# A change to a kernel

A Trainium2 kernel in raw Bass. Each change is traced through the code before it is run; then its result is given, and at the end why.

## The inputs

From the reference program:

~~~python
kernel_name = 'mk_vit_tower_d1_tok_img768_r4_ab8a28'
~~~

The reference program's inputs, by name, type and shape:

~~~text
x: float32 [64, 3, 128, 128]
L0_tok_patch_w: float32 [192, 3, 16, 16]
L0_tok_patch_b: float32 [192]
L0_tok_ln_g: float32 [192]
L0_tok_ln_b: float32 [192]
L0_tok_qkv_w: float32 [192, 576]
L0_tok_qkv_b: float32 [576]
L0_tok_proj_w: float32 [192, 192]
L0_tok_proj_b: float32 [192]
L0_tok_ff1_w: float32 [192, 768]
L0_tok_ff1_b: float32 [768]
L0_tok_ff2_w: float32 [768, 192]
L0_tok_ff2_b: float32 [192]
L0_attn_in_proj_weight: float32 [576, 192]
L0_attn_in_proj_bias: float32 [576]
L0_attn_logit_scale: float32 [12, 1, 1]
L0_attn_head_scale: float32 [12, 1, 1]
L0_attn_out_w: float32 [192, 192]
L0_attn_out_b: float32 [192]
L0_ffn_wq: float32 [192, 192]
L0_ffn_bq: float32 [192]
L0_ffn_wk: float32 [192, 192]
L0_ffn_bk: float32 [192]
L0_ffn_wv: float32 [192, 192]
L0_ffn_bv: float32 [192]
L0_ffn_wo: float32 [192, 192]
L0_ffn_bo: float32 [192]
L0_ffn_ln1_g: float32 [192]
L0_ffn_ln1_b: float32 [192]
L0_ffn_ln2_g: float32 [192]
L0_ffn_ln2_b: float32 [192]
L0_ffn_fc1_w: float32 [768, 192]
L0_ffn_fc1_b: float32 [768]
L0_ffn_fc2_w: float32 [192, 768]
L0_ffn_fc2_b: float32 [192]
L0_ffn_r_ln_g: float32 [192]
L0_ffn_r_ln_b: float32 [192]
L0_ffn_r_in_w: float32 [128, 192]
L0_ffn_r_in_b: float32 [128]
L0_ffn_r_o1_w: float32 [128, 256]
L0_ffn_r_o1_b: float32 [128]
L0_ffn_r_o2_w: float32 [64, 128]
L0_ffn_r_o2_b: float32 [64]
L0_ffn_r_o3_w: float32 [4, 64]
L0_ffn_r_o3_b: float32 [4]
L0_ffn_lra_down: float32 [3, 64, 192]
L0_ffn_lra_up: float32 [3, 192, 64]
~~~

## The kernel

This version passes the check below. Parts that the changes do not touch are left out, as marked.

~~~python
from contextlib import ExitStack
import numpy as np
# ... lines 3 to 8 stand in the diff
AX = mybir.AxisListType.X
IMAGES, SEQ, DIM, HEADS, MLP = 64, 64, 192, 12, 768
PATCH, CHANNELS = 16, 3
FEATS = CHANNELS * PATCH * PATCH
P = 128
HALF = DIM // 2
HD = DIM // HEADS
HH = HEADS // 2
TOKENS = IMAGES * SEQ
GROUP = 512
TILES = GROUP // P
GROUPS = TOKENS // GROUP
KP = FEATS // P
KM = MLP // P
PART = 256
PARTS = TOKENS // PART
UNITS = 2 * TOKENS // P
UPP = 2 * PART // P
UPG = 8
RHD, RH2, BITS = 128, 64, 2
RANK3 = 192
ROW = DIM + 8
# ... lines 31 to 36 stand in the diff
        body(i, lambda lag, i=i: 0 <= i - lag < turns)
    with engine.Fori(lags + 1, turns) as i:
        body(i, lambda lag: True)
    for i in range(turns, turns + lags):
        body(i, lambda lag, i=i: 0 <= i - lag < turns)
def sweep_pairs(engine, turns, lags, body):
# ... lines 43 to 49 left out
def wait(engine, sem, value):
    if isinstance(value, int) and value <= 0:
        return
    engine.wait_ge(sem, value)
def waits(engine, *pairs):
    values = [v for _, v in pairs]
    for v in values:
        if not isinstance(v, int):
            engine.compute_val(v)
    for (sem, _), value in zip(pairs, values):
        wait(engine, sem, value)
class Memory:
    def __init__(self, nc, ctx, phase):
        self.nc, self.ctx, self.phase, self.held = nc, ctx, phase, []
        ctx.callback(self.clear)
# ... lines 65 to 72 stand in the diff
        self.held.append(self.nc.alloc_semaphore(f"{self.phase}_{name}"))
        return self.held[-1]
    def sems(self, name, n):
        return [self.sem(f"{name}{i}") for i in range(n)]
def load_weights(nc, mem, w, ins):
    done = {k: mem.sem(f"loaded_{k}") for k in ("patch", "ff", "tok", "cos", "ffn")}
    counts = dict.fromkeys(done, 0)
    plan = {k: [] for k in done}
    def take(which, dst, src):
        plan[which].append((dst, src))
        counts[which] += 16
    def chunked(which, name, key, rows, chunks, cols, bias=None):
        w[name] = mem.sb(name, [rows + (bias is not None), chunks, cols])
# ... lines 86 to 91 left out
    def spread(which, name, key, cols):
        w[name] = mem.sb(name, [P, cols])
        take(which, w[name][:, :], ins[key].rearrange("(a n) -> a n", a=1).to_broadcast([P, cols]))
    def plain(which, name, key, rows, cols):
        w[name] = mem.sb(name, [rows, cols])
# ... lines 97 to 103 left out
    chunked("ff", "ff1", "tok_ff1_w", HALF, 2, MLP, "tok_ff1_b")
    chunked("ff", "ff2", "tok_ff2_w", P, KM, DIM)
    column("ff", "ff2_col", "tok_ff2_b", HALF, 2)
    spread("ff", "ff2_b", "tok_ff2_b", DIM)
# ... lines 108 to 114 left out
    chunked("ffn", "r_in_raw", "r_in_w", HALF, 2, RHD)
    chunked("ffn", "ffn_qkv_raw", "ffn_qkv_w", HALF, 2, 3 * DIM)
    chunked("ffn", "fc1_raw", "fc1_w", HALF, 2, MLP)
# ... lines 118 to 120 left out
    chunked("ffn", "r_o1", "r_o1_w", RHD, 2, RHD)
    column("ffn", "r_o1_b", "ffn_r_o1_b", RHD, 1)
    plain("ffn", "r_o2", "r_o2_w", RHD, RH2)
# ... lines 124 to 131 left out
    w["fold_bias"] = mem.sb("fold_bias", [1, RHD + 3 * DIM + MLP])
    for at, key, n in ((0, "ffn_r_in_b", RHD), (RHD, "ffn_qkv_b", 3 * DIM), (RHD + 3 * DIM, "ffn_fc1_b", MLP)):
        take("ffn", w["fold_bias"][0:1, at:at + n], ins[key].rearrange("(a n) -> a n", a=1))
    w["done"], w["counts"], w["plan"] = done, counts, plan
def start_loads(engine, w, which):
    for dst, src in w["plan"][which]:
        engine.dma_start(dst, src).then_inc(w["done"][which], 16)
def layer(pe, out, lhs, rhs):
# ... lines 140 to 145 stand in the diff
    return slice(n * size, (n + 1) * size)
def patch_phase(nc, w, patches, x1_dram, y_dram):
    with ExitStack() as ctx:
        mem = Memory(nc, ctx, "patch")
        raw = mem.sb("raw", [P, 2, KP, GROUP])
        xr = mem.sb("xr", [P, TILES, DIM])
        stats = mem.sb("stats", [P, TILES, 6])
        mv = mem.sb("mv", [P, TILES, 2])
        vare = mem.sb("vare", [P, TILES])
        power = mem.sb("power", [P, TILES])
        rstd = mem.sb("rstd", [P, TILES])
        posb = mem.sb("posb", [P, DIM])
# ... lines 158 to 164 stand in the diff
        ps_t = [mem.ps(f"ps_t{i}") for i in range(2)]
        ps_h = [mem.ps(f"ps_h{i}") for i in range(2)]
        ps_y = [mem.ps(f"ps_y{i}") for i in range(2)]
        raw_loaded = mem.sems("raw_loaded", 2)
        const_set = mem.sem("const_set")
        posb_set = mem.sem("posb_set")
        patched = mem.sem("patched")
        evacuated = mem.sem("evacuated")
        counted = mem.sem("counted")
        measured = mem.sem("measured")
        varied = mem.sem("varied")
        rooted = mem.sem("rooted")
        normed = mem.sem("normed")
# ... lines 178 to 183 stand in the diff
        y_summed = mem.sem("y_summed")
        y_ready = mem.sem("y_ready")
        x1_stored = mem.sem("x1_stored")
        y_stored = mem.sem("y_stored")
        with nc.Block() as block:
            @block.sync
            def _(sp):
                start_loads(sp, w, "patch")
                sp.dma_start(raw[:, 0, :, :], patches[0]).then_inc(raw_loaded[0], 16)
                start_loads(sp, w, "ff")
                def turn(i, par, active):
                    if active(0) and not (isinstance(i, int) and i == 0):
                        wait(sp, patched, TILES * (i - 1))
                        sp.dma_start(raw[:, par, :, :], patches[i]).then_inc(raw_loaded[par], 16)
                    if isinstance(i, int) and i == 1:
# ... lines 199 to 207 left out
            def _(pe):
                pe.wait_ge(w["done"]["patch"], w["counts"]["patch"])
                pe.wait_ge(const_set, 2)
                def turn(i, par, active):
                    if active(1):
                        wait(pe, placed, TILES * i)
                        for c in range(2):
                            wait(pe, xt_ready, 2 * (i - 2) + c + 1 if not (isinstance(i, int) and i < 2) else 0)
                            for t in range(TILES):
                                last = pe.transpose(ps_t[c][0:HALF, span(t, P)], x1[:, t, span(c, HALF)], w["ident"][:, :])
                            last.then_inc(turned, 1)
                    if active(0):
                        wait(pe, raw_loaded[par], 16 * (i // 2 + 1) if isinstance(i, int) else 8 * (i - par) + 16)
                        for t in range(TILES):
                            wait(pe, evacuated, TILES * i + t - 1)
                            layer(pe, ps_patch[t % 2][:, 0:DIM],
                                  [raw[:, par, k, span(t, P)] for k in range(KP)],
# ... lines 225 to 235 stand in the diff
                                if m == 0:
                                    wait(pe, gelued, KM * (i - 1) + k + 1)
                                last = pe.matmul(ps_y[m][0:HALF, :], w["ff2"][:, k, span(m, HALF)], hT[:, k, :],
                                                 start=(k == 0), stop=(k == KM - 1))
                            last.then_inc(y_summed, 1)
                sweep_pairs(pe, GROUPS, 1, turn)
            @block.scalar
            def _(act):
                act.wait_ge(w["done"]["ff"], w["counts"]["ff"])
                def turn(i, par, active):
                    if active(1):
                        for k in range(KM):
                            wait(act, hidden, KM * (i - 1) + k + 1)
                            act.activation(hT[:, k, :], ps_h[k % 2][:, :], ACT.Gelu_apprx_tanh).then_inc(gelued, 1)
# ... lines 250 to 255 left out
                        for a in range(2):
                            act.dma_start(y_dram[2 * (i - 1) + a], yT[:, :, span(a, PART)]).then_inc(y_stored, 16)
                sweep_pairs(act, GROUPS, 1, turn)
            @block.gpsimd
            def _(pool):
                pool.memset(power[:, :], -0.5).then_inc(const_set, 1)
                pool.wait_ge(w["done"]["patch"], w["counts"]["patch"])
                pool.tensor_tensor(posb[:, :], w["ln_b"][:, :], w["pe"][:, :], ALU.add).then_inc(posb_set, 1)
                pool.wait_ge(const_set, 2)
# ... lines 265 to 272 left out
                        wait(pool, x1_stored, 16 * i)
                        wait(pool, turned, 2 * i)
                        for t in range(TILES):
                            wait(pool, gained, TILES * i + t + 1)
                            pool.tensor_tensor(x1[:, t, :], xg[:, t, :], posb[:, :], ALU.add).then_inc(placed, 1)
# ... lines 278 to 291 stand in the diff
                            dve.tensor_tensor(xr[:, t, :], ps_patch[t % 2][:, 0:DIM], w["patch_b"][:, :], ALU.add).then_inc(evacuated, 1)
                            wait(dve, evacuated, TILES * i + t + 1)
                            dve.bn_stats(stats[:, t, :], xr[:, t, :]).then_inc(counted, 1)
                            dve.drain()
                            dve.bn_aggr(mv[:, t, :], stats[:, t, :]).then_inc(measured, 1)
                        wait(dve, measured, TILES * i + TILES)
                        dve.tensor_scalar(vare[:, :], mv[:, :, 1], EPS, None, ALU.add).then_inc(varied, 1)
                        wait(dve, rooted, i + 1)
                        wait(dve, gained, TILES * i)
# ... lines 301 to 306 stand in the diff
    qkv_w = w[{"tok": "tok_qkv", "cos": "cos_qkv", "ffn": "ffn_qkv"}[kind]]
    proj_w = w[{"tok": "tok_proj", "cos": "cos_proj", "ffn": "ffn_proj"}[kind]]
    loaded = w["done"][kind], w["counts"][kind]
    L_S, L_V, L_VCOPY = (9, 6, 8) if cos else (4, 5, 5)
    L_SUM, L_T, L_PV = L_S + 1, L_S + 3, L_S + 4
    L_PROJ = L_PV + 1
# ... lines 313 to 316 left out
    with ExitStack() as ctx:
        mem = Memory(nc, ctx, kind)
        xT = mem.sb("xT", [HALF + 1, 2, 2, PART])
# ... lines 320 to 356 left out
        const_set = mem.sem("const_set")
# ... lines 358 to 406 left out
        with nc.Block() as block:
            @block.sync
            def _(sp):
                def load(j, par):
                    wait(sp, v_mm, j - 1)
                    sp.dma_start(xT[0:HALF, par, :, :], x_src(j)).then_inc(x_loaded[par], 16)
# ... lines 413 to 419 left out
                sp.wait_ge(const_set, 5)
                def step(i, u, active):
                    lag, at = (7, 0) if cos else (0, 1)
                    j, par, _, r = part(i, u, lag)
                    if active(lag) and r == at:
                        waits(sp, (qk_ready if cos else k_ready, 2 * j + 2 if cos else j + 1), (scored, UPP * (j - 1)))
                        for h in range(HH):
                            rows = span(h, HD)
                            sp.dma_start(kmask[rows, par, :, h, :], qkT[rows, par, 2:4, :]).then_inc(kmask_loaded[par], 16)
                    if not cos:
                        j, par, _, r = part(i, u, L_PROJ + 1)
                        if active(L_PROJ + 1) and r == UPP - 1:
                            wait(sp, out_ready, 2 * (j + 1))
                            sp.dma_start(out_dram[j], outb[:, par, :, :]).then_inc(stored[par], 16)
                            if not (isinstance(j, int) and j + 2 >= PARTS):
                                load_res(j + 2, par)
                    j, par, _, r = part(i, u, L_V)
                    if active(L_V) and r == 0 and not (isinstance(j, int) and j + 2 >= PARTS):
# ... lines 438 to 443 left out
            def _(pe):
                pe.wait_ge(*loaded)
                pe.wait_ge(const_set, 5)
                def project_part(out, cols, par, into):
                    for m in range(2):
                        c0 = cols + m * HALF
                        last = layer(pe, out[0:HALF, span(m, PART)],
                                     [qkv_w[0:HALF, 0, c0:c0 + HALF], qkv_w[0:HALF + 1, 1, c0:c0 + HALF]],
                                     [xT[0:HALF, par, 0, :], xT[0:HALF + 1, par, 1, :]])
                    last.then_inc(into, 1)
                def step(i, u, active):
                    if active(L_S):
# ... lines 456 to 461 left out
                        for a in range(2):
                            cols = slice(t * P + a * SEQ, t * P + (a + 1) * SEQ)
                            last = pe.matmul(ps_s[ring][span(a, SEQ), 0:HH * SEQ], qkT[:, par, c, cols],
                                             kmask[:, par, c, :, cols], start=True, stop=True)
                        last.then_inc(scored, 1)
                    if active(L_T):
# ... lines 468 to 470 left out
                        for b in range(3):
                            last = pe.transpose(ps_pt[ring][:, span(b, P)],
                                                probs[:, (u - L_T) % 4, 2 * b:2 * b + 2, :].rearrange("p h k -> p (h k)"),
                                                w["ident"][:, :])
                        last.then_inc(turned, 1)
                    j, par, before, r = part(i, u, L_N)
                    if cos and active(L_N) and r == 0:
                        for t in range(2):
                            wait(pe, qkn_ready, 2 * j + t + 1)
                            wait(pe, qk_copied, 2 * min(j + 1, PARTS - 1) + t + 1 if isinstance(j, int) else 2 * (j + 1) + t + 1)
                            for m in range(4):
                                last = pe.transpose(ps_x[t][0:HALF, span(m, P)], qkn[:, t, span(m, HALF)], w["ident"][:, :])
                            last.then_inc(qkt, 1)
# ... lines 484 to 492 left out
                    if active(L_V) and r == 0:
                        if cos:
                            wait(pe, v_ready, j)
                        else:
                            wait(pe, k_ready, min(j + 2, PARTS) if isinstance(j, int) else j + 2)
                        for a in range(4):
                            for odd in range(2):
                                c0 = V0 + odd * HALF
                                last = layer(pe, ps_v[span(odd, SEQ), span(a, HALF)],
                                             [xT[0:HALF, par, 0, span(a, SEQ)], xT[0:HALF + 1, par, 1, span(a, SEQ)]],
                                             [qkv_w[0:HALF, 0, c0:c0 + HALF], qkv_w[0:HALF + 1, 1, c0:c0 + HALF]])
                        last.then_inc(v_mm, 1)
                    if active(L_PV):
# ... lines 506 to 512 left out
                        for a in range(2):
                            for b in range(3):
                                last = pe.matmul(ps_o[span(b, 2 * HD), c * P + a * SEQ:c * P + (a + 1) * SEQ],
                                                 vblk[:, par, 2 * t + a, 3 * c + b, :], probsT[:, ring, b, span(a, SEQ)],
                                                 start=True, stop=True)
                        last.then_inc(mixed, 1)
                    j, par, before, r = part(i, u, 0)
                    if active(0) and cos and r == 0:
                        wait(pe, x_loaded[par], 16 * (before + 1))
                        for t in range(2):
                            wait(pe, qk_ready, 2 * (j - 2) + t + 1 if not (isinstance(j, int) and j < 2) else 0)
                            wait(pe, qk_copied, 2 * (j - 1) + t + 1 if not (isinstance(j, int) and j < 1) else 0)
                            layer(pe, ps_x[t][:, 0:2 * DIM], [xT[0:HALF, par, 0, span(t, P)], xT[0:HALF + 1, par, 1, span(t, P)]],
                                  [qkv_w[0:HALF, 0, 0:2 * DIM], qkv_w[0:HALF + 1, 1, 0:2 * DIM]]).then_inc(qk_mm, 1)
                    if not cos and active(L_PROJ):
                        j, par, before, r = part(i, u, L_PROJ)
                        if r % 2:
# ... lines 530 to 532 left out
                            layer(pe, ps_r[:, 0:DIM], [oT[0:HALF, t, 0, :], oT[0:HALF + 1, t, 1, :]],
# ... lines 534 to 536 left out
            def _(act):
# ... lines 538 to 540 left out
                def step(i, u, active):
# ... lines 542 to 552 left out
                    if active(0) and cos and r == 1:
                        for t in range(2):
                            wait(act, qk_mm, 2 * j + t + 1)
                            wait(act, norm_summed, 2 * (j - 1) + t + 1 if not (isinstance(j, int) and j == 0) else 0)
                            act.activation(square[:, t, :], ps_x[t][:, 0:2 * DIM], ACT.Square).then_inc(squared, 1)
                            wait(act, qkn_ready, 2 * (j - 1) + t + 1 if not (isinstance(j, int) and j == 0) else 0)
# ... lines 559 to 578 left out
                    if cos and active(L_N) and r == 0:
                        for t in range(2):
# ... lines 581 to 584 left out
                            act.activation(qkT[0:HALF, par, :, span(t, P)],
                                           ps_x[t][0:HALF, :].rearrange("p (c t) -> p c t", c=4), ACT.Copy).then_inc(qk_ready, 1)
                    j, par, before, r = part(i, u, L_VCOPY)
                    if active(L_VCOPY) and r == 0:
                        wait(act, v_mm, j + 1)
                        wait(act, mixed, UPP * (j - 1))
                        for odd in range(2):
                            last = act.activation(vblk[span(odd, SEQ), par, :, :, span(odd, HD)],
                                                   ps_v[span(odd, SEQ), 0:4 * HALF].rearrange("p (a b d) -> p a b d", a=4, d=HD),
                                                  ACT.Copy)
                        last.then_inc(v_ready, 1)
                run(act, step)
            @block.gpsimd
            def _(pool):
                pool.memset(kmask[:, 0, :, :, :], 0.0).then_inc(const_set, 1)
                pool.memset(kmask[:, 1, :, :, :], 0.0).then_inc(const_set, 1)
# ... lines 601 to 626 left out
            def _(dve):
                dve.memset(xT[HALF:HALF + 1, :, :, :], 1.0).then_inc(const_set, 1)
                dve.memset(qkT[HALF:P, :, :, :], 0.0).then_inc(const_set, 1)
                if not cos:
                    dve.memset(oT[HALF:HALF + 1, :, :, :], 1.0)
                dve.memset(vblk[:, :, :, :, :], 0.0).then_inc(const_set, 1)
# ... lines 633 to 638 left out
                dve.wait_ge(const_set, 5)
                def step(i, u, active):
# ... lines 641 to 652 left out
                    if active(L_S):
# ... lines 654 to 659 left out
                        dve.tensor_tensor(shifted[:, ring, :, :], scores,
                                          rowmax[:, ring, :].unsqueeze(2).to_broadcast([P, HH, SEQ]), ALU.subtract).then_inc(shift_done, 1)
# ... lines 662 to 669 left out
                    if cos and active(0) and r == 1:
# ... lines 671 to 679 left out
                        dve.tensor_scalar(rnorm[:, :, :].bitcast(I32), floor2[:, :, :].bitcast(I32), -0.5, float(RSQRT_BITS),
                                          ALU.mult, ALU.add).then_inc(guessed, 1)
                    j, par, before, r = part(i, u, 4)
                    if cos and active(4) and r == 0:
# ... lines 684 to 695 left out
                        for t in range(2):
                            wait(dve, qk_copied, 2 * j + t + 1)
                            wait(dve, qkt, 2 * (j - 1) + t + 1 if not (isinstance(j, int) and j == 0) else 0)
# ... lines 699 to 705 left out
                        wait(dve, kmask_loaded[par], 16 * HH * before)
                        dve.tensor_copy(qkT[0:HALF, par, 2:4, :],
                                        ps_x[0][0:HALF, :].rearrange("p (c t) -> p c t", c=2)).then_inc(k_ready, 1)
                run(dve, step)
def mlp_phase(nc, w, x2_dram, h_dram, big):
    with ExitStack() as ctx:
# ... lines 712 to 718 stand in the diff
        mv = mem.sb("mv", [P, TILES, 2])
        vare = mem.sb("vare", [P, TILES])
        power = mem.sb("power", [P, TILES])
        rstd = mem.sb("rstd", [P, TILES])
        un = mem.sb("un", [P, TILES, DIM])
        ps_t = [mem.ps(f"ps_t{i}") for i in range(2)]
        ps_u = [mem.ps(f"ps_u{i}") for i in range(2)]
        ps_h = [mem.ps(f"ps_h{i}") for i in range(2)]
        ps_f = [mem.ps(f"ps_f{i}") for i in range(2)]
        const_set = mem.sem("const_set")
# ... lines 729 to 734 stand in the diff
        summed = mem.sem("summed")
        added = mem.sem("added")
        counted, measured = mem.sem("counted"), mem.sem("measured")
        varied, rooted = mem.sem("varied"), mem.sem("rooted")
        normed = mem.sem("normed")
        u_turned = mem.sem("u_turned")
        u_ready = mem.sem("u_ready")
        h_stored = mem.sem("h_stored")
        with nc.Block() as block:
            @block.sync
            def _(sp):
# ... lines 746 to 754 left out
            @block.tensor
            def _(pe):
                pe.wait_ge(const_set, 2)
                def turn(i, active):
                    if active(1):
# ... lines 760 to 767 stand in the diff
                            wait(pe, u_ready, 2 * (i - 3) + c + 1 if not (isinstance(i, int) and i < 3) else 0)
                            for t in range(TILES):
                                last = pe.transpose(ps_u[c][0:HALF, span(t, P)], un[:, t, span(c, HALF)], w["ident"][:, :])
                            last.then_inc(u_turned, 1)
                    if active(0):
                        wait(pe, x2_loaded, 16 * (i + 1))
                        for c in range(2):
                            wait(pe, xt_ready, 2 * (i - 1) + c + 1 if not (isinstance(i, int) and i < 1) else 0)
                            for t in range(TILES):
                                last = pe.transpose(ps_t[c][0:HALF, span(t, P)], x2[:, t, span(c, HALF)], w["ident"][:, :])
                            last.then_inc(turned, 1)
                    if active(1):
                        wait(pe, gelued, KM * i)
                        for t in range(TILES):
                            wait(pe, added, TILES * (i - 1) + t - 1)
                            layer(pe, ps_f[t % 2][:, 0:DIM], [hT[:, k, span(t, P)] for k in range(KM)],
# ... lines 784 to 786 left out
            def _(act):
                def turn(i, active):
                    if active(1):
                        for k in range(KM):
                            wait(act, hidden, KM * (i - 1) + k + 1)
                            wait(act, summed, TILES * (i - 1))
                            act.activation(hT[:, k, :], ps_h[k % 2][:, :], ACT.Gelu_apprx_tanh).then_inc(gelued, 1)
# ... lines 794 to 801 left out
            def _(pool):
                pool.memset(power[:, :], -0.5).then_inc(const_set, 1)
                pool.wait_ge(const_set, 2)
# ... lines 805 to 807 left out
                        wait(pool, added, TILES * (i - 1))
                        pool.tensor_tensor(x2b[:, :, :], x2[:, :, :],
                                           w["ff2_b"][:, :].unsqueeze(1).to_broadcast([P, TILES, DIM]), ALU.add).then_inc(biased, 1)
                        wait(pool, varied, i)
                        pool.tensor_tensor(rstd[:, :], vare[:, :], power[:, :], ALU.pow).then_inc(rooted, 1)
# ... lines 813 to 825 stand in the diff
                        for t in range(TILES):
                            n = TILES * (i - 1) + t + 1
                            wait(dve, summed, n)
                            dve.tensor_tensor(h[:, t, :], ps_f[t % 2][:, 0:DIM], x2b[:, t, :], ALU.add).then_inc(added, 1)
                            wait(dve, added, n)
# ... lines 831 to 837 left out
                        for t in range(TILES):
                            last = dve.tensor_scalar(un[:, t, :], h[:, t, :], mv[:, t, 0:1], rstd[:, t:t + 1],
                                                     ALU.subtract, ALU.mult)
                        last.then_inc(normed, 1)
                sweep(dve, GROUPS, 2, turn)
def fold_phase(nc, w):
    jobs = (("r_in", "r_ln", RHD, 0), ("ffn_qkv", "ln1", 3 * DIM, RHD), ("fc1", "ln2", MLP, RHD + 3 * DIM))
    pieces = [(name, norm, a, min(a + 512, n), at) for name, norm, n, at in jobs for a in range(0, n, 512)]
    with ExitStack() as ctx:
        mem = Memory(nc, ctx, "fold")
        bias_row = mem.sb("bias_row", [1, RHD + 3 * DIM + MLP])
# ... lines 849 to 853 left out
        with nc.Block() as block:
            @block.tensor
            def _(pe):
                pe.wait_ge(w["done"]["ffn"], w["counts"]["ffn"])
                for (name, norm, a, b, at), bank in zip(pieces, banks):
                    raw = w[name + "_raw"]
                    layer(pe, bank[0:1, 0:b - a], [w[norm + "_b"][:, c:c + 1] for c in range(2)],
                          [raw[:, c, a:b] for c in range(2)]).then_inc(shifted, 1)
            @block.vector
            def _(dve):
                dve.wait_ge(w["done"]["ffn"], w["counts"]["ffn"])
                dve.wait_ge(w["done"]["cos"], w["counts"]["cos"])
# ... lines 866 to 872 left out
                for n, (name, norm, a, b, at) in enumerate(pieces):
# ... lines 874 to 878 left out
            def _(sp):
# ... lines 880 to 883 left out
def router_phase(nc, w, big, h_dram, h4_dram, z_dram, bits_dram, zn_dram):
    with ExitStack() as ctx:
        mem = Memory(nc, ctx, "router")
        oT = mem.sb("oT", [HALF + 1, 2, GROUP])
# ... lines 888 to 900 left out
        znT = mem.sb("znT", [HALF + 1, 2, GROUP])
        eT = mem.sb("eT", [P, GROUP])
        esum = mem.sb("esum", [P, 8])
        emean = mem.sb("emean", [P, 8])
        h1 = mem.sb("h1", [P, GROUP])
        h2 = mem.sb("h2", [RH2 + 1, GROUP])
# ... lines 907 to 911 left out
        ps_t = [mem.ps(f"ps_t{i}") for i in range(2)]
        ps_e, ps_1, ps_2, ps_l = (mem.ps(f"ps_{x}") for x in "e12l")
        const_set = mem.sem("const_set")
# ... lines 915 to 935 left out
        with nc.Block() as block:
            @block.sync
            def _(sp):
                def turn(i, active):
# ... lines 940 to 947 left out
                    if active(2):
                        wait(sp, znt_ready, 2 * (i - 1))
                        for a in range(2):
                            sp.dma_start(zn_dram[2 * (i - 2) + a], znT[0:HALF, :, span(a, PART)]).then_inc(zn_stored, 16)
# ... lines 952 to 960 left out
            def _(pe):
                pe.wait_ge(const_set, 5)
                def turn(i, active):
                    if active(3):
                        wait(pe, mean_ready, i - 2)
                        wait(pe, h1_ready, i - 3)
                        layer(pe, ps_1[:, :].rearrange("p (b n) -> p b n", n=SEQ), [w["r_o1"][:, 0, :], w["r_o1"][:, 1, :]],
                              [eT[:, :].rearrange("p (b n) -> p b n", n=SEQ),
                               emean[:, :].unsqueeze(2).to_broadcast([P, 8, SEQ])]).then_inc(h1_mm, 1)
                    if active(1):
                        wait(pe, o_ready, 2 * i)
                        for t in range(TILES):
                            wait(pe, added, TILES * (i - 1) + t - 1)
                            layer(pe, ps_a[t % 2][:, 0:DIM], halves(oT, span(t, P)),
# ... lines 975 to 979 left out
                    if active(2):
                        wait(pe, zn_ready, i - 1)
                        for c in range(2):
                            wait(pe, znt_ready, 2 * (i - 3) + c + 1 if not (isinstance(i, int) and i < 3) else 0)
                            for t in range(TILES):
                                last = pe.transpose(ps_t[c][0:HALF, span(t, P)], zn[:, t, span(c, HALF)], w["ident"][:, :])
                            last.then_inc(turned, 1)
                    if active(3):
                        wait(pe, h2_ready, i - 2)
                        wait(pe, route_step, RS * (i - 3))
                        for t in range(TILES):
                            last = pe.matmul(ps_l[:, span(t, 2 * BITS)], h2[:, span(t, P)], w["r_o3"][:, :], start=True, stop=True)
                        last.then_inc(l_mm, 1)
                    if active(2):
                        wait(pe, znt_ready, 2 * (i - 1))
                        wait(pe, e_ready, i - 2)
                        layer(pe, ps_e[:, :], [w["r_in"][0:HALF, 0, :], w["r_in"][0:HALF + 1, 1, :]],
                              halves(znT, slice(0, GROUP))).then_inc(e_mm, 1)
                sweep(pe, GROUPS, 3, turn)
            @block.scalar
            def _(act):
                def turn(i, active):
# ... lines 1002 to 1015 left out
                    if active(2):
                        for c in range(2):
# ... lines 1018 to 1020 left out
                            act.activation(znT[0:HALF, c, :], ps_t[c][0:HALF, :], ACT.Copy).then_inc(znt_ready, 1)
# ... lines 1022 to 1026 left out
            def _(pool):
                pool.memset(power[:, :], -0.5).then_inc(const_set, 1)
                pool.wait_ge(const_set, 5)
# ... lines 1030 to 1037 left out
            def _(dve):
                dve.memset(oT[HALF:HALF + 1, :, :], 1.0).then_inc(const_set, 1)
                dve.memset(znT[HALF:HALF + 1, :, :], 1.0).then_inc(const_set, 1)
                dve.memset(h2[RH2:RH2 + 1, :], 1.0).then_inc(const_set, 1)
                dve.memset(route[:, :, :], 0.0).then_inc(const_set, 1)
                dve.wait_ge(const_set, 5)
                def turn(i, active):
                    if active(1):
# ... lines 1046 to 1064 left out
                        for t in range(TILES):
                            dve.tensor_scalar(z[:, t, :], h4[:, t, :], mv[:, t, 0:1], rstd[:, t:t + 1],
                                              ALU.subtract, ALU.mult).then_inc(z_ready, 1)
# ... lines 1068 to 1070 left out
                        for t in range(TILES):
                            last = dve.tensor_scalar(zn[:, t, :], z[:, t, :], rz[:, t:t + 1], None, ALU.mult)
                        last.then_inc(zn_ready, 1)
                    if active(3):
# ... lines 1075 to 1079 left out
                        pairs = logits[:, :, :].rearrange("p t (b l) -> p t b l", l=2)
                        dve.tensor_tensor(beat[:, :, :], pairs[:, :, :, 1], pairs[:, :, :, 0], ALU.is_gt).then_inc(route_step, 1)
# ... lines 1082 to 1086 left out
                        dve.tensor_tensor(route[:, :, 3], route[:, :, 1], both[:, :], ALU.subtract).then_inc(route_step, 1)
                        dve.tensor_tensor(route[:, :, 4], route[:, :, 0], both[:, :], ALU.subtract).then_inc(route_step, 1)
                        dve.scalar_tensor_tensor(beat[:, :, 0], route[:, :, 0], -1.0, route[:, :, 1], ALU.mult, ALU.subtract).then_inc(select_step, 1)
# ... lines 1090 to 1101 left out
def last_phase(nc, w, h5_dram, bits_dram, h4_dram, out_dram):
    with ExitStack() as ctx:
        mem = Memory(nc, ctx, "last")
        h5 = mem.sb("h5", [P, TILES, DIM])
        h5r = mem.sb("h5r", [P, TILES, DIM])
        bits = mem.sb("bits", [P, TILES, 8])
        h4 = mem.sb("h4", [P, TILES, DIM])
        select = mem.sb("select", [P, TILES, 8])
        stats = mem.sb("stats", [P, TILES, 6])
        mv = mem.sb("mv", [P, TILES, 2])
        vare = mem.sb("vare", [P, TILES])
# ... lines 1113 to 1119 stand in the diff
        outT = mem.sb("outT", [HALF, 2, GROUP])
        down = mem.sb("down", [P, TILES, RANK3])
        downT = mem.sb("downT", [HALF, 2, GROUP])
        base = mem.sb("base", [P, TILES, DIM])
        fin = mem.sb("fin", [P, TILES, DIM])
        ps_t = [mem.ps(f"ps_t{i}") for i in range(2)]
        ps_h = [mem.ps(f"ps_h{i}") for i in range(2)]
        ps_f = [mem.ps(f"ps_f{i}") for i in range(2)]
        ps_d = [mem.ps(f"ps_d{i}") for i in range(2)]
        const_set = mem.sem("const_set")
        h5_loaded, r_loaded, s_loaded = mem.sem("h5_loaded"), mem.sem("r_loaded"), mem.sem("s_loaded")
        counted, measured = mem.sem("counted"), mem.sem("measured")
# ... lines 1132 to 1137 stand in the diff
        biased = mem.sem("biased")
        out_ready = mem.sem("out_ready")
        o_turned, ot_ready = mem.sem("o_turned"), mem.sem("ot_ready")
        downed, down_ready = mem.sem("downed"), mem.sem("down_ready")
        d_turned, dt_ready = mem.sem("d_turned"), mem.sem("dt_ready")
        upped = mem.sem("upped")
# ... lines 1144 to 1146 left out
        with nc.Block() as block:
            @block.sync
            def _(sp):
# ... lines 1150 to 1167 left out
            def _(pe):
                pe.wait_ge(const_set, 2)
                def transposes(source, into, rows=HALF):
                    for c in range(2):
                        for t in range(TILES):
                            last = pe.transpose(ps_t[c][0:rows, span(t, P)], source[:, t, span(c, HALF)], w["ident"][:, :])
                        last.then_inc(into, 1)
                def second(i, t):
                    wait(pe, biased, TILES * (i - 2) + t - 1)
                    layer(pe, ps_f[t % 2][:, 0:DIM], [hT[:, k, span(t, P)] for k in range(KM)],
# ... lines 1178 to 1188 stand in the diff
                        wait(pe, xt_ready, 2 * (i - 1) if not isinstance(i, int) else 2 * min(i - 1, GROUPS))
                        transposes(out, o_turned)
                    if active(1):
                        wait(pe, normed, i)
                        wait(pe, ot_ready, 2 * (i - 2))
                        if isinstance(i, int):
                            wait(pe, dt_ready, 2 * (i - 3))
                        transposes(xn, turned)
                    if active(3):
                        wait(pe, ot_ready, 2 * (i - 2))
                        for t in range(TILES):
# ... lines 1200 to 1204 left out
                            layer(pe, ps_d[t % 2][:, 0:RANK3], [outT[:, c, span(t, P)] for c in range(2)],
# ... lines 1206 to 1210 left out
                    if active(3):
                        wait(pe, down_ready, TILES * (i - 2))
                        wait(pe, xt_ready, 2 * i if not isinstance(i, int) else 2 * min(i, GROUPS))
# ... lines 1214 to 1217 left out
                    if active(3):
                        wait(pe, dt_ready, 2 * (i - 2))
                        for t in range(TILES):
                            if t >= 2:
                                wait(pe, fin_ready, TILES * (i - 3) + t - 1)
                            layer(pe, ps_d[t % 2][:, 0:DIM], [downT[:, c, span(t, P)] for c in range(2)],
# ... lines 1224 to 1226 left out
            def _(act):
                def turn(i, active):
                    if active(2):
                        for k in range(KM):
                            wait(act, hidden, KM * (i - 2) + k + 1)
                            wait(act, summed, TILES * (i - 2))
                            act.activation(hT[:, k, :], ps_h[k % 2][:, :], ACT.Gelu).then_inc(gelued, 1)
                    if active(3):
                        for c in range(2):
                            wait(act, o_turned, 2 * (i - 3) + c + 1)
                            wait(act, downed, TILES * (i - 3))
                            act.activation(outT[:, c, :], ps_t[c][0:HALF, :], ACT.Copy).then_inc(ot_ready, 1)
                        for c in range(2):
                            wait(act, d_turned, 2 * (i - 3) + c + 1)
                            wait(act, upped, TILES * (i - 3))
                            act.activation(downT[:, c, :], ps_t[c][0:HALF, :], ACT.Copy).then_inc(dt_ready, 1)
                sweep(act, GROUPS, 3, turn)
            @block.gpsimd
            def _(pool):
                pool.memset(power[:, :], -0.5).then_inc(const_set, 1)
                pool.wait_ge(const_set, 2)
# ... lines 1248 to 1251 left out
                    if active(3):
                        wait(pool, s_loaded, 32 * (i - 2))
                        wait(pool, out_ready, TILES * (i - 2))
                        wait(pool, fin_ready, TILES * (i - 3))
                        pool.tensor_tensor(base[:, :, :], h4[:, :, :], out[:, :, :], ALU.add).then_inc(based, 1)
# ... lines 1257 to 1263 stand in the diff
                        for t in range(TILES):
                            n = TILES * (i - 1) + t + 1
                            dve.bn_stats(stats[:, t, :], h5[:, t, :]).then_inc(counted, 1)
                            dve.drain()
                            dve.bn_aggr(mv[:, t, :], stats[:, t, :]).then_inc(measured, 1)
# ... lines 1269 to 1271 left out
                        wait(dve, turned, 2 * (i - 1))
                        for t in range(TILES):
                            last = dve.tensor_scalar(xn[:, t, :], h5[:, t, :], mv[:, t, 0:1], rstd[:, t:t + 1],
                                                     ALU.subtract, ALU.mult)
                        last.then_inc(normed, 1)
# ... lines 1277 to 1283 stand in the diff
                            wait(dve, downed, TILES * (i - 3) + t + 1)
                            if t == 0:
                                wait(dve, d_turned, 2 * (i - 3))
                            dve.tensor_tensor(down[:, t, :].rearrange("p (k r) -> p k r", k=3),
                                              ps_d[t % 2][:, 0:RANK3].rearrange("p (k r) -> p k r", k=3),
# ... lines 1289 to 1311 left out
def vit_tower(nc, ins, out, scratch):
    tiles4 = lambda x: x.rearrange("(g t) p f -> g p t f", t=TILES)
    tiles2 = lambda x: x.rearrange("(g t) p f -> g p t f", t=2)
    s = scratch
    with ExitStack() as ctx:
# ... lines 1317 to 1324 stand in the diff
            mlp_phase(nc, w, tiles4(s["x2"]), tiles4(s["h"]), big)
            attention_phase(nc, w, "cos", lambda j: big[0:HALF, :, bass.ds(PART * j, PART)], None, None, big)
            fold_phase(nc, w)
            router_phase(nc, w, big, tiles4(s["h"]), tiles4(s["h4"]), tiles4(s["zb"])[:, :, :, 0:DIM],
                         tiles4(s["zb"])[:, :, :, DIM:ROW], s["zn"])
# ... lines 1330 to 1334 left out
COLUMNS = {"tok_ff2_b": HALF, "head_scale": HALF, "ffn_r_o1_b": RHD, "ffn_r_o2_b": RH2, **dict.fromkeys(NORMS, HALF)}
UNSPREAD = [k for k in COLUMNS if k != "tok_ff2_b"]
def positions():
    pos = np.arange(SEQ, dtype=np.float32)[:, None]
    i = np.arange(DIM // 2, dtype=np.float32)[None, :]
# ... lines 1340 to 1343 left out
def lay_out(inputs):
    x = {k.replace("L0_", ""): np.asarray(v) for k, v in inputs.items()}
    side = x["x"].shape[2] // PATCH
    tokens = x["x"].reshape(IMAGES, CHANNELS, side, PATCH, side, PATCH).transpose(1, 3, 5, 0, 2, 4).reshape(KP, P, GROUPS, GROUP)
    def qkv(wt):
        v = wt[..., 2 * DIM:].reshape(*wt.shape[:-1], HEADS // 2, 2, HD)
        v = np.swapaxes(v, -3, -2).reshape(*wt.shape[:-1], DIM)
        return np.concatenate([wt[..., :2 * DIM], v], axis=-1)
    a = {
# ... lines 1353 to 1355 left out
        "ident": np.eye(P, dtype=np.float32),
# ... lines 1357 to 1379 left out
def kernel(**inputs):
# ... lines 1381 to 1384 left out
    ins = {k: nc.dram_tensor(f"in_{k}", v.shape, mybir.dt.from_np(v.dtype), kind="ExternalInput").ap() for k, v in arrays.items()}
    out = nc.dram_tensor("out", (TOKENS // P, P, DIM), F32, kind="ExternalOutput").ap()
    scratch = {k: nc.dram_tensor(f"scratch_{k}", shape, F32, kind="Internal").ap() for k, shape in SCRATCH.items()}
# ... lines 1388 to 1390 left out
~~~

## The check

Each version is built for the chip and then run in the instruction-level simulator with its race detector on. The run must end, and the outputs must be finite and agree with the reference within bounds. A version can fail by a data race, a semaphore race, a deadlock, NaN or inf, wrong values, a read of memory that it has not written, or a refusal by the build. The simulator fills memory that was never written with NaN and refuses most reads of bytes that still belong to an earlier tile.

## Change 1, to the kernel above

~~~diff
--- before.py
+++ after.py
@@ -3,6 +3,7 @@
 import concourse.bass as bass
 from concourse import mybir
 F32 = mybir.dt.float32
+F32R = mybir.dt.float32r
 I32 = mybir.dt.int32
 ALU = mybir.AluOpType
 ACT = mybir.ActivationFunctionType
@@ -31,6 +32,7 @@
 EPS = 1e-5
 LOGIT_SCALE_MAX = float(np.log(100.0))
 NORM_MIN2 = 1e-24
+HIGH_BITS = -(1 << 12)
 RSQRT_BITS = 0x5F3759DF
 def sweep(engine, turns, lags, body):
     for i in range(lags + 1):
@@ -65,8 +67,8 @@
     def clear(self):
         self.nc.clear_and_free_semaphores(self.held)
         self.nc.all_engine_barrier()
-    def sb(self, name, shape):
-        return self.ctx.enter_context(self.nc.sbuf_tensor(f"{self.phase}_{name}", shape, F32))
+    def sb(self, name, shape, dtype=F32):
+        return self.ctx.enter_context(self.nc.sbuf_tensor(f"{self.phase}_{name}", shape, dtype))
     def ps(self, name, shape=(P, 512)):
         return self.ctx.enter_context(self.nc.psum_tensor(f"{self.phase}_{name}", list(shape), F32))
     def sem(self, name):
@@ -140,6 +142,24 @@
     for n, (a, b) in enumerate(zip(lhs, rhs)):
         last = pe.matmul(out, a, b, start=(n == 0), stop=(n == len(lhs) - 1))
     return last
+def split_layer(pe, out, lhs, rhs):
+    pairs = [(a[m], b[n]) for a, b in zip(lhs, rhs) for m, n in ((0, 0), (0, 1), (1, 0))]
+    for n, (a, b) in enumerate(pairs):
+        last = pe.matmul(out, a, b, start=(n == 0), stop=(n == len(pairs) - 1))
+    return last
+def split(dve, x, masked, high, low, steps, n):
+    dve.tensor_scalar(masked.bitcast(I32), x.bitcast(I32), HIGH_BITS, None, ALU.bitwise_and).then_inc(steps, 1)
+    wait(dve, steps, n + 1)
+    dve.tensor_copy(high, masked).then_inc(steps, 1)
+    return dve.tensor_tensor(low, x, masked, ALU.subtract)
+def split_weights(dve, w, name, steps):
+    for c in range(2):
+        last = split(dve, *(w[x][0:HALF + c, c, :] for x in (name, "masked", f"{name}_high", f"{name}_low")), steps, 2 * c)
+    return last
+def split_chunk(high, low, k):
+    return [(high[0:HALF + c, c, span(k, P)], low[0:HALF + c, c, span(k, P)]) for c in range(2)]
+def split_halves(x):
+    return [(x[0:HALF + c, 0, c, :], x[0:HALF + c, 1, c, :]) for c in range(2)]
 def halves(x, cols):
     return [x[0:HALF, 0, cols], x[0:HALF + 1, 1, cols]]
 def span(n, size):
@@ -158,7 +178,8 @@
         xn = mem.sb("xn", [P, TILES, DIM])
         xg = mem.sb("xg", [P, TILES, DIM])
         x1 = mem.sb("x1", [P, TILES, DIM])
-        xT = mem.sb("xT", [HALF + 1, 2, GROUP])
+        xm = mem.sb("xm", [HALF, GROUP])
+        xT = mem.sb("xT", [HALF + 1, 2, 2, GROUP], F32R)
         hT = mem.sb("hT", [P, KM, GROUP])
         yT = mem.sb("yT", [HALF, 2, GROUP])
         ps_patch = [mem.ps(f"ps_patch{i}") for i in range(2)]
@@ -178,6 +199,9 @@
         gained = mem.sem("gained")
         placed = mem.sem("placed")
         turned = mem.sem("turned")
+        weight_step = mem.sem("weight_step")
+        weight_split = mem.sem("weight_split")
+        xt_step = mem.sem("xt_step")
         xt_ready = mem.sem("xt_ready")
         hidden = mem.sem("hidden")
         gelued = mem.sem("gelued")
@@ -225,11 +249,11 @@
                                   [w["patch_w"][:, k, :] for k in range(KP)]).then_inc(patched, 1)
                     if active(1):
                         wait(pe, w["done"]["ff"], w["counts"]["ff"])
+                        wait(pe, weight_split, 1)
                         wait(pe, xt_ready, 2 * i)
                         for k in range(KM):
                             wait(pe, gelued, KM * (i - 1) + k - 1)
-                            layer(pe, ps_h[k % 2][:, :], [w["ff1"][0:HALF, 0, span(k, P)], w["ff1"][0:HALF + 1, 1, span(k, P)]],
-                                  halves(xT, slice(0, GROUP))).then_inc(hidden, 1)
+                            split_layer(pe, ps_h[k % 2][:, :], split_chunk(w["ff1_high"], w["ff1_low"], k), split_halves(xT)).then_inc(hidden, 1)
                         for m in range(2):
                             wait(pe, y_ready, 2 * (i - 1) + m - 1)
                             for k in range(KM):
@@ -278,14 +302,16 @@
                 sweep_pairs(pool, GROUPS, 1, turn)
             @block.vector
             def _(dve):
-                dve.memset(xT[HALF:HALF + 1, :, :], 1.0).then_inc(const_set, 1)
+                dve.memset(xT[HALF:HALF + 1, 0, :, :].bitcast(F32), 1.0)
+                dve.memset(xT[HALF:HALF + 1, 1, :, :].bitcast(F32), 0.0).then_inc(const_set, 1)
                 dve.wait_ge(w["done"]["patch"], w["counts"]["patch"])
                 def turn(i, par, active):
                     if active(1):
                         for c in range(2):
                             wait(dve, turned, 2 * (i - 1) + c + 1)
                             wait(dve, hidden, KM * (i - 1))
-                            dve.tensor_copy(xT[0:HALF, c, :], ps_t[c][0:HALF, :]).then_inc(xt_ready, 1)
+                            split(dve, ps_t[c][0:HALF, :], xm[:, :], xT[0:HALF, 0, c, :], xT[0:HALF, 1, c, :],
+                                  xt_step, 4 * (i - 1) + 2 * c).then_inc(xt_ready, 1)
                     if active(0):
                         for t in range(TILES):
                             wait(dve, patched, TILES * i + t + 1)
@@ -301,6 +327,9 @@
                         for t in range(TILES):
                             dve.tensor_scalar(xn[:, t, :], xr[:, t, :], mv[:, t, 0:1], rstd[:, t:t + 1],
                                               ALU.subtract, ALU.mult).then_inc(normed, 1)
+                    if isinstance(i, int) and i == 0:
+                        dve.wait_ge(w["done"]["ff"], w["counts"]["ff"])
+                        split_weights(dve, w, "ff1", weight_step).then_inc(weight_split, 1)
                 sweep_pairs(dve, GROUPS, 1, turn)
 def attention_phase(nc, w, kind, x_src, res_dram, out_dram, big):
     cos = kind == "cos"
@@ -712,7 +741,8 @@
         mem = Memory(nc, ctx, "mlp")
         x2 = mem.sb("x2", [P, TILES, DIM])
         x2b = mem.sb("x2b", [P, TILES, DIM])
-        xT = mem.sb("xT", [HALF + 1, 2, GROUP])
+        xm = mem.sb("xm", [HALF, GROUP])
+        xT = mem.sb("xT", [HALF + 1, 2, 2, GROUP], F32R)
         hT = mem.sb("hT", [P, KM, GROUP])
         h = mem.sb("h", [P, TILES, DIM])
         stats = mem.sb("stats", [P, TILES, 6])
@@ -729,6 +759,7 @@
         x2_loaded = mem.sem("x2_loaded")
         biased = mem.sem("biased")
         turned = mem.sem("turned")
+        xt_step = mem.sem("xt_step")
         xt_ready = mem.sem("xt_ready")
         hidden = mem.sem("hidden")
         gelued = mem.sem("gelued")
@@ -760,8 +791,7 @@
                         wait(pe, xt_ready, 2 * i)
                         for k in range(KM):
                             wait(pe, gelued, KM * (i - 1) + k - 1)
-                            layer(pe, ps_h[k % 2][:, :], [w["ff1"][0:HALF, 0, span(k, P)], w["ff1"][0:HALF + 1, 1, span(k, P)]],
-                                  halves(xT, slice(0, GROUP))).then_inc(hidden, 1)
+                            split_layer(pe, ps_h[k % 2][:, :], split_chunk(w["ff1_high"], w["ff1_low"], k), split_halves(xT)).then_inc(hidden, 1)
                     if active(2):
                         wait(pe, normed, i - 1)
                         for c in range(2):
@@ -813,13 +843,15 @@
                 sweep(pool, GROUPS, 2, turn)
             @block.vector
             def _(dve):
-                dve.memset(xT[HALF:HALF + 1, :, :], 1.0).then_inc(const_set, 1)
+                dve.memset(xT[HALF:HALF + 1, 0, :, :].bitcast(F32), 1.0)
+                dve.memset(xT[HALF:HALF + 1, 1, :, :].bitcast(F32), 0.0).then_inc(const_set, 1)
                 def turn(i, active):
                     if active(0):
                         for c in range(2):
                             wait(dve, turned, 2 * i + c + 1)
                             wait(dve, hidden, KM * i)
-                            dve.tensor_copy(xT[0:HALF, c, :], ps_t[c][0:HALF, :]).then_inc(xt_ready, 1)
+                            split(dve, ps_t[c][0:HALF, :], xm[:, :], xT[0:HALF, 0, c, :], xT[0:HALF, 1, c, :],
+                                  xt_step, 4 * i + 2 * c).then_inc(xt_ready, 1)
                     if active(1):
                         wait(dve, biased, i)
                         wait(dve, h_stored, 16 * (i - 1))
@@ -1113,7 +1145,8 @@
         power = mem.sb("power", [P, TILES])
         rstd = mem.sb("rstd", [P, TILES])
         xn = mem.sb("xn", [P, TILES, DIM])
-        xT = mem.sb("xT", [HALF + 1, 2, GROUP])
+        xm = mem.sb("xm", [HALF, GROUP])
+        xT = mem.sb("xT", [HALF + 1, 2, 2, GROUP], F32R)
         hT = mem.sb("hT", [P, KM, GROUP])
         ffb = mem.sb("ffb", [P, 2, DIM])
         out = mem.sb("out", [P, TILES, DIM])
@@ -1132,6 +1165,9 @@
         varied, rooted = mem.sem("varied"), mem.sem("rooted")
         normed = mem.sem("normed")
         turned = mem.sem("turned")
+        weight_step = mem.sem("weight_step")
+        weight_split = mem.sem("weight_split")
+        xt_step = mem.sem("xt_step")
         xt_ready = mem.sem("xt_ready")
         hidden, gelued = mem.sem("hidden"), mem.sem("gelued")
         summed = mem.sem("summed")
@@ -1178,11 +1214,11 @@
                           [w["fc2"][:, k, :] for k in range(KM)]).then_inc(summed, 1)
                 def turn(i, active):
                     if active(2):
+                        wait(pe, weight_split, 1)
                         wait(pe, xt_ready, 2 * (i - 1))
                         for k in range(KM):
                             wait(pe, gelued, KM * (i - 2) + k - 1)
-                            layer(pe, ps_h[k % 2][:, :], [w["fc1"][0:HALF, 0, span(k, P)], w["fc1"][0:HALF + 1, 1, span(k, P)]],
-                                  halves(xT, slice(0, GROUP))).then_inc(hidden, 1)
+                            split_layer(pe, ps_h[k % 2][:, :], split_chunk(w["fc1_high"], w["fc1_low"], k), split_halves(xT)).then_inc(hidden, 1)
                     if active(3):
                         wait(pe, out_ready, TILES * (i - 2))
                         wait(pe, dt_ready, 2 * (i - 3))
@@ -1257,7 +1293,9 @@
                 sweep(pool, GROUPS, 3, turn)
             @block.vector
             def _(dve):
-                dve.memset(xT[HALF:HALF + 1, :, :], 1.0).then_inc(const_set, 1)
+                dve.memset(xT[HALF:HALF + 1, 0, :, :].bitcast(F32), 1.0)
+                dve.memset(xT[HALF:HALF + 1, 1, :, :].bitcast(F32), 0.0).then_inc(const_set, 1)
+                split_weights(dve, w, "fc1", weight_step).then_inc(weight_split, 1)
                 def turn(i, active):
                     if active(1):
                         wait(dve, h5_loaded, 16 * i)
@@ -1277,7 +1315,8 @@
                         for c in range(2):
                             wait(dve, turned, 2 * (i - 1) + c + 1)
                             wait(dve, hidden, KM * (i - 1))
-                            dve.tensor_copy(xT[0:HALF, c, :], ps_t[c][0:HALF, :]).then_inc(xt_ready, 1)
+                            split(dve, ps_t[c][0:HALF, :], xm[:, :], xT[0:HALF, 0, c, :], xT[0:HALF, 1, c, :],
+                                  xt_step, 4 * (i - 1) + 2 * c).then_inc(xt_ready, 1)
                     if active(3):
                         wait(dve, s_loaded, 32 * (i - 2))
                         for t in range(TILES):
@@ -1317,8 +1356,10 @@
         mem = Memory(nc, ctx, "weights")
         w = {}
         load_weights(nc, mem, w, ins)
-        for name, cols in (("r_in", RHD), ("ffn_qkv", 3 * DIM), ("fc1", MLP)):
+        for name, cols in (("r_in", RHD), ("ffn_qkv", 3 * DIM), ("fc1", MLP), ("masked", MLP)):
             w[name] = mem.sb(name, [HALF + 1, 2, cols])
+        for name in ("ff1_high", "ff1_low", "fc1_high", "fc1_low"):
+            w[name] = mem.sb(name, [HALF + 1, 2, MLP], F32R)
         patch_phase(nc, w, ins["patches"], tiles4(s["x1"]), s["y"])
         attention_phase(nc, w, "tok", lambda j: s["y"][j], tiles2(s["x1"]), tiles2(s["x2"]), None)
         with nc.sbuf_tensor("by_token", [HALF, 2, TOKENS], F32) as big:
~~~

### Trace

1. The diff, hunk by hunk.
- Constants: `F32R`, `HIGH_BITS = -(1 << 12)`; `sb` gains a `dtype` argument.
- Helpers: `split_layer` (three matmuls per chunk), `split` (mask, copy, subtract on VectorE), `split_weights`, `split_chunk`, `split_halves`.
- `patch_phase`: new `xm` [96, 512] F32; `xT` becomes [97, 2, 2, 512] F32R; semaphores `weight_step`, `weight_split`, `xt_step`; PE waits `weight_split` and calls `split_layer` into `ps_h`; two memsets through `bitcast(F32)`; `split` replaces the copy out of `ps_t[c]`; `split_weights` on "ff1" at i = 0.
- `mlp_phase`: the same `xm`, `xT`, `xt_step`, memsets, `split`, `split_layer`.
- `last_phase`: the same, plus `split_weights` on "fc1" before the sweep.
- `vit_tower`: `masked` [97, 2, 768] F32 and four F32R weight tensors of that shape.

2. Space. Each weight tensor is 2 × 768 × 4 = 6144 bytes per partition, five make 30720. `xT` grows from 4096 to 8192 and `xm` adds 2048 per phase. `big` is 2 × 4096 × 4 = 32768. Many allocations are left out, so the total cannot be formed.

3. Shapes and banks. `split_chunk` gives [96, 128] for c = 0 and [97, 128] for c = 1; `split_halves` gives [96, 512] and [97, 512]. Six matmuls go into `ps_h[k % 2]`, 512 columns, one bank, `start` on n = 0 and `stop` on n = 5. Both operands are F32R. Row 96 of `xT` holds 1.0 in the high half and 0.0 in the low half, so pairs (0,0) and (1,0) add bias high plus bias low, and pair (0,1) adds zero. The bias enters once.

4. Who writes the new names? `split_weights` writes rows 0:96 for c = 0 and 0:97 for c = 1 of `masked`, `_high` and `_low`, exactly the rows `split_chunk` reads. `ff1` is allocated with `rows + (bias is not None)` = 97 rows; the loads inside `chunked` are left out. `fc1` is produced in `fold_phase`, whose lines are left out, and `clear` puts `all_engine_barrier` between phases. `mlp_phase` reads `ff1_high` after that barrier, so it needs no `weight_split`.

5. Operands. The mask reads `ps_t[c]` bitcast to I32 on VectorE, one PSUM input, a 4-byte dtype. The subtract has one PSUM input (`x`) and one SBUF input (`xm`). In `split_weights` both SBUF inputs start at partition 0. The memsets start at partition 96, a quadrant start. How the builder treats an F32R output of VectorE or an F32-view memset of an F32R tensor, the Trainium skill does not say; this stays an open risk of refusal.

6. Values. The mask clears the low 12 mantissa bits; `low = x - masked` is exact in fp32. The dropped low × low term is about 2^-22 relative, too small to move the result.

7. `weight_split` and the barrier order. VectorE at i = 0 waits `w["done"]["ff"]`, whose loads SP issues with no earlier wait. PE waits `weight_split >= 1` first at i = 1. One increment, one target, no cycle.

8. Counting `steps` in `split_weights`. c = 0, n = 0: mask M0 gives 1, `wait(dve, steps, 1)`, copy C0 gives 2, subtract S0 no increment. c = 1, n = 2: M1 gives 3, wait for 3, C1 gives 4, S1 increments `weight_split`. The read of `masked` after its write is closed by the wait. Does M1 overwrite what C0 or S0 still read? M1 writes `masked[0:97, 1, :]`, they read `masked[0:96, 0, :]`: disjoint columns. PE reads c = 1 `_high` and c = 0 `_low` on the strength of S1's increment alone, which rests on completion order within VectorE; the Trainium skill page "PSUM — Partial Sum Buffer" states the VectorE queue is strict FIFO, a statement on issue, so this is noted as a lesser exposure.

9. Counting `xt_step` in `patch_phase`. i = 1: c = 0 has n = 0, wait 1, count ends at 2; c = 1 has n = 2, wait 3, ends at 4. i = 2: n = 4, wait 5; n = 6, wait 7. i = 8 (last, GROUPS = 8): n = 28, wait 29; n = 30, wait 31, ends at 32. `mlp_phase` uses 4i + 2c with `active(0)`, the same sequence. Counts agree, and each target is met by the mask itself. `n + 1` inside `Fori` is an expression, as other waits are.

10. `xm` is one buffer for both c. At i = 1, c = 0 the stream is: M0 writes `xm[:, :]`; wait `xt_step >= 1`; C0 reads `xm`, increments `xt_step`; S0 reads `xm`, increments `xt_ready` to 1. Then c = 1: `wait(dve, turned, 2)`, `wait(dve, hidden, 0)` (dropped, value 0), and M1 writes `xm[:, :]`, all 96 × 512 elements again. Does any wait put S0's and C0's completion before M1's write?
- `turned >= 2` comes from PE's transposes for c = 1. Their waits are `placed >= 4` and `xt_ready` at `0` for i < 2. For later i the value is `2 * (i - 2) + c + 1`, e.g. 4 at i = 3, c = 1, which is turn 2's S1; turn 3's S0 makes 5. No chain through PE includes S0.
- `hidden >= 6 * (i - 1)` covers the previous turn only.
- `wait(dve, steps, 3)` comes after M1, too late.
- VectorE never waits on `xt_ready`, and no `drain` stands between S0 and M1.
The Trainium skill page "VectorE: DVE Perf Modes" measures that consecutive VectorE instructions without a semaphore overlap enough to read stale data, so queue order is no fence; it measures read-after-write, not write-after-read. The kernel itself guards same-engine write-after-read, e.g. `wait(act, summed, ...)` style guards across engines and `wait(dve, evacuated, ...)`, `dve.drain()` within VectorE. S0's read and M1's write touch identical bytes, adjacent in the queue, with no semaphore edge: an unordered pair.

11. Across turns. S1 of turn i against M0 of turn i+1: `hidden >= 6i` follows PE's `wait(pe, xt_ready, 2 * i)`, which includes S1. Closed. The same chain closes the overwrite of `xT` against PE's reads.

12. `xT` ready for PE. `xt_ready` sits on S, while C writes the high half with only `xt_step`; the first memset (1.0) carries no increment and `const_set` sits on the second. Both rely on in-order completion (C at c = 1), the lesser exposure of step 8. `ps_t[c]` release to PE through `xt_ready` on S, its last reader, holds.

13. `mlp_phase` and `last_phase` repeat step 10 with their own `xm`; they run later.

14. Weighing. A build refusal over F32R or space would come first but no printed line shows one. The write of `xm` by M1 against the reads by C0 and S0 has no ordering wait on any schedule, first met in `patch_phase` at i = 1, c = 1. Whether the detector counts a same-engine write-after-read is the open point. The forecast is a data race on `xm`.

Verdict before the run: it fails with a data race (chance of passing: 36 in 100).

### Result

The version failed with a data race.

~~~text
RaceCondition: Single-core race (core 0)
WRITE(patch_xm) without proper synchronization with prior op READ(patch_xm) which is DVE instruction #28, but this WRITE is only synchronized with DVE instructions through #26.
Prior Instruction I-987 : DVE TensorTensor out=[dt.float32r@patch_xT_set+1024:[[2048, 96], [1, 512]]] in=[dt.float32@patch_ps_t0_set:[[512, 96], [1, 512]], dt.float32@patch_xm_set:[[512, 96], [1, 512]]] op=AluOpType.subtract  update:S[patch_xt_ready]++1
Current Instruction I-989 : DVE TensorScalarPtr wait:S[patch_turned]>=2 out=[dt.int32@patch_xm_set:[[512, 96], [1, 512]]] in=[dt.int32@patch_ps_t1_set:[[512, 96], [1, 512]], -4096] op0=AluOpType.bitwise_and reverse0=False op1=AluOpType.bypass reverse1=False apply_transpose=False is_tensor_scalar_addr=False is_scalar_tensor_tensor=False is_tensor_tensor_scan=False negate_second_output=False  update:S[patch_xt_step]++1
~~~

## Trying a fix

Step 10 found it: I-987 is S0 (DVE #28, reading `patch_xm`), I-989 is M1, ordered only through #26, which is M0. The repair must put S0 before M1: VectorE waits on `xt_ready` ahead of each `split`. `mlp_phase` and `last_phase` share the slip and get the same wait.

~~~diff
--- before.py
+++ after.py
@@ -311,4 +311,5 @@
                             wait(dve, turned, 2 * (i - 1) + c + 1)
                             wait(dve, hidden, KM * (i - 1))
+                            wait(dve, xt_ready, 2 * (i - 1) + c)
                             split(dve, ps_t[c][0:HALF, :], xm[:, :], xT[0:HALF, 0, c, :], xT[0:HALF, 1, c, :],
                                   xt_step, 4 * (i - 1) + 2 * c).then_inc(xt_ready, 1)
@@ -851,4 +852,5 @@
                             wait(dve, turned, 2 * i + c + 1)
                             wait(dve, hidden, KM * i)
+                            wait(dve, xt_ready, 2 * i + c)
                             split(dve, ps_t[c][0:HALF, :], xm[:, :], xT[0:HALF, 0, c, :], xT[0:HALF, 1, c, :],
                                   xt_step, 4 * i + 2 * c).then_inc(xt_ready, 1)
@@ -1316,4 +1318,5 @@
                             wait(dve, turned, 2 * (i - 1) + c + 1)
                             wait(dve, hidden, KM * (i - 1))
+                            wait(dve, xt_ready, 2 * (i - 1) + c)
                             split(dve, ps_t[c][0:HALF, :], xm[:, :], xT[0:HALF, 0, c, :], xT[0:HALF, 1, c, :],
                                   xt_step, 4 * (i - 1) + 2 * c).then_inc(xt_ready, 1)
~~~

Before the mask of half c, `xt_ready` has been raised 2 * (i - 1) + c times, or 2 * i + c in `mlp_phase`, all by earlier subtracts on the same queue, so the wait is always met and covers S0 and the copy before it. It adds no memory and no cycle between engines. What remains is a fault that the first stop hid: the F32R matmuls' values, or the copies and the unsignalled first memset, if completion order within VectorE is not credited. Chance of passing: 85 in 100.

The patched version passed the check.

The run confirms that the check passes with the three waits in place; the patched version was not run on a chip. The patch cures the fault and keeps the split. It gives up any overlap of the next mask with the previous subtract. For c = 0 the wait repeats an order that step 11 already found through `hidden`. `xt_ready` is raised by the subtract alone, so the copy's read of `xm` is covered only through completion order within VectorE, which the check accepts. The hunks for `mlp_phase` and `last_phase` were not tested alone.

## Why change 1 failed

The rule comes from the message: for two VectorE instructions such as these, the race detector requires a write after a read of the same bytes to be synchronized with that read, even though both are on one engine. Before the change `dve.tensor_copy` took `ps_t[c]` straight into its own half of `xT`, so no scratch was shared between the two values of `c`.

Harm on a chip is unsettled: the Trainium skill page "VectorE: DVE Perf Modes" is cited here for its measurements of read-after-write between consecutive VectorE instructions, and this pair is a write after a read.

The trace in hindsight. Step 10 decided it. One remark there is false: "guards same-engine write-after-read", citing `wait(dve, evacuated, ...)` and `dve.drain()`. Both guard read-after-write, on `xr` and on `stats`, and `wait(act, summed, ...)` orders ScalarE after PE. The result settles step 14's open point: the detector counts a same-engine write-after-read. It also shows that the build accepts the F32R operands and the space (steps 2 and 5). The exposures of steps 8 and 12 remain in the patched version and the check accepts them; that settles nothing about the chip. Step 4 left open the writers of `ff1` and `fc1`, which stand in left-out lines.

To carry over. When a change adds one scratch buffer that a loop reuses on the same engine, find the last read of trip n and the first write of trip n + 1, and check that something before that write is ordered after that read, also for the inner loop index: a wait that covers the read's increment, directly or through another engine as `hidden` does for c = 0, or a drain of that engine.
